# A change to a kernel

A Trainium2 kernel in Tile for eight cores. Each change is traced through the code before it is run; then its result is given, and at the end why.

## The reference

~~~python
import numpy as np
import jax
import jax.numpy as jnp
def _softmax(x, axis=-1):
    return jax.nn.softmax(x, axis=axis)
def _gelu(x):
    return jax.nn.gelu(x, approximate=True)
def _silu(x):
    return jax.nn.silu(x)
def _sigmoid(x):
    return jax.nn.sigmoid(x)
def _layernorm(x, axis=-1, eps=1e-05):
    m = jnp.mean(x, axis=axis, keepdims=True)
    v = jnp.var(x, axis=axis, keepdims=True)
    return (x - m) / jnp.sqrt(v + eps)
def _scatter_add(tgt, idx, src, axis=0):
    return tgt.at[idx].add(src)
def _segment_sum(src, seg, n):
    return jax.ops.segment_sum(src, seg, n)
kernel_name = 'mk_xattn_ffn_d1_seqx_r2_340537'
def setup_float32(seed: int=0):
    np.random.seed(seed)
    _w = jnp.asarray
    def _rec_inputs():
        import jax
        import jax.numpy as jnp
        _rk = jax.random.key(0)
        x = -0.000125 + 0.9999 * jax.random.normal(jax.random.fold_in(_rk, 1), (8, 512, 2048), jnp.float32)
        _lenS = 512 - jax.random.randint(jax.random.fold_in(_rk, 7), (8,), 0, max(1, 512 // 4) + 1, jnp.int32)
        _lenS2 = 512 - jax.random.randint(jax.random.fold_in(_rk, 8), (8,), 0, max(1, 512 // 4) + 1, jnp.int32)
        _ctx_4096P = jax.random.normal(jax.random.fold_in(_rk, 11), (8, 16, 2048), jnp.float32)
        _ctx_4096c = jax.random.dirichlet(jax.random.fold_in(_rk, 511), 0.3 * jnp.ones((16,), jnp.float32), (8, 512))
        _ctx_4096t = jnp.einsum('bsk,bkd->bsd', _ctx_4096c, _ctx_4096P)
        _ctx_4096t = _ctx_4096t * jax.lax.rsqrt(jnp.mean(jnp.square(_ctx_4096t)) + 1e-12) * 0.953939
        ctx_4096 = -1.52775e-05 + 0.999936 * (_ctx_4096t + 0.3 * jax.random.normal(jax.random.fold_in(_rk, 611), (8, 512, 2048), jnp.float32))
        return (x, ctx_4096)
    x, ctx_4096 = _rec_inputs()
    def _L0_xattn_setup():
        import jax, jax.numpy as jnp
        import numpy as np
        H = 8
        C = 2
        def _autocorrelation(Q, K, V):
            B, L, D = Q.shape
            d = D // H
            q = Q.reshape(B, L, H, d).transpose(0, 2, 1, 3)
            k = K.reshape(B, L, H, d).transpose(0, 2, 1, 3)
            v = V.reshape(B, L, H, d).transpose(0, 2, 1, 3)
            qf = jnp.fft.fft(q, axis=2)
            kf = jnp.fft.fft(k, axis=2)
            corr = jnp.fft.ifft(qf * jnp.conj(kf), axis=2).real
            topk = int(C * np.log(L))
            w, idx = jax.lax.top_k(corr.transpose(0, 1, 3, 2), topk)
            w = jax.nn.softmax(w, axis=-1)
            pos = jnp.arange(L)[:, None]
            out = jnp.zeros_like(v)
            for i in range(topk):
                g = jnp.minimum(idx[:, :, None, :, i] + pos, L - 1)
                out = out + w[:, :, None, :, i] * jnp.take_along_axis(v, g, axis=2)
            return out.transpose(0, 2, 1, 3).reshape(B, L, D)
        key = jax.random.key(0)
        k1, k2, k3 = jax.random.split(key, 3)
        B, L, D = (16, 256, 2048)
        Q = jax.random.normal(k1, (B, L, D), dtype=jnp.float32)
        K = jax.random.normal(k2, (B, L, D), dtype=jnp.float32)
        V = jax.random.normal(k3, (B, L, D), dtype=jnp.float32)
        return {'Q': Q, 'K': K, 'V': V}
    _L0_xattn_all = _L0_xattn_setup()
    _L0_xattn_in = {k: v for k, v in _L0_xattn_all.items() if k in ()}
    del _L0_xattn_all
    def _L0_ffn_setup():
        import jax, jax.numpy as jnp
        import numpy as np
        key = jax.random.key(0)
        k = jax.random.split(key, 6)
        x = jax.random.normal(k[0], (4, 1024, 2048), jnp.float32)
        W = jax.random.normal(k[1], (2048, 2048), jnp.float32) * 0.02
        bias = jax.random.normal(k[2], (2048,), jnp.float32) * 0.02
        A = jax.random.normal(k[3], (16, 16, 2048), jnp.float32) * 0.02
        Bf = jax.random.normal(k[4], (16, 2048, 16), jnp.float32) * 0.02
        coeffs = jax.random.uniform(k[5], (16,), jnp.float32)
        scales = jnp.full((16,), 0.5, jnp.float32)
        return {'x': x, 'W': W, 'bias': bias, 'A': A, 'Bf': Bf, 'coeffs': coeffs, 'scales': scales}
    _L0_ffn_all = _L0_ffn_setup()
    _L0_ffn_in = {k: v for k, v in _L0_ffn_all.items() if k in ('W', 'bias', 'A', 'Bf', 'coeffs', 'scales')}
    del _L0_ffn_all
    return {'x': x, 'ctx_4096': ctx_4096, 'L0_ffn_W': _L0_ffn_in['W'], 'L0_ffn_bias': _L0_ffn_in['bias'], 'L0_ffn_A': _L0_ffn_in['A'], 'L0_ffn_Bf': _L0_ffn_in['Bf'], 'L0_ffn_coeffs': _L0_ffn_in['coeffs'], 'L0_ffn_scales': _L0_ffn_in['scales']}
def reference_float32(x, ctx_4096, L0_ffn_W, L0_ffn_bias, L0_ffn_A, L0_ffn_Bf, L0_ffn_coeffs, L0_ffn_scales):
    import jax
    import jax.numpy as jnp
    def _L0_xattn_ref(Q, K, V):
        import jax, jax.numpy as jnp
        import numpy as np
        H = 8
        C = 2
        def _autocorrelation(Q, K, V):
            B, L, D = Q.shape
            d = D // H
            q = Q.reshape(B, L, H, d).transpose(0, 2, 1, 3)
            k = K.reshape(B, L, H, d).transpose(0, 2, 1, 3)
            v = V.reshape(B, L, H, d).transpose(0, 2, 1, 3)
            qf = jnp.fft.fft(q, axis=2)
            kf = jnp.fft.fft(k, axis=2)
            corr = jnp.fft.ifft(qf * jnp.conj(kf), axis=2).real
            topk = int(C * np.log(L))
            w, idx = jax.lax.top_k(corr.transpose(0, 1, 3, 2), topk)
            w = jax.nn.softmax(w, axis=-1)
            pos = jnp.arange(L)[:, None]
            out = jnp.zeros_like(v)
            for i in range(topk):
                g = jnp.minimum(idx[:, :, None, :, i] + pos, L - 1)
                out = out + w[:, :, None, :, i] * jnp.take_along_axis(v, g, axis=2)
            return out.transpose(0, 2, 1, 3).reshape(B, L, D)
        return _autocorrelation(Q, K, V)
    def _L0_ffn_ref(x, W, bias, A, Bf, coeffs, scales):
        import jax, jax.numpy as jnp
        import numpy as np
        out = jnp.einsum('bsd,od->bso', x, W) + bias
        xa = jnp.einsum('bsd,erd->ebsr', x, A)
        w = coeffs * scales
        upd = jnp.einsum('ebsr,eor,e->bso', xa, Bf, w)
        return out + upd
    x = x + _L0_xattn_ref(_layernorm(x, axis=-1), ctx_4096, ctx_4096)
    x = x + _L0_ffn_ref(_layernorm(x, axis=-1), L0_ffn_W, L0_ffn_bias, L0_ffn_A, L0_ffn_Bf, L0_ffn_coeffs, L0_ffn_scales)
    return x
_drawn_inputs = setup_float32
def setup_float32(seed=0):
    import zlib
    import numpy as np
    out = dict(_drawn_inputs(seed))
    spreads = {'L0_ffn_scales': (0.5, 0.6)}
    factors = {'L0_ffn_bias': 4.778, 'L0_ffn_coeffs': 2.712}
    for name, (base, spread) in spreads.items():
        noise = np.random.default_rng([zlib.crc32(name.encode()), seed]).standard_normal(out[name].shape)
        drawn = base * np.exp(spread * noise) if base else spread * noise
        out[name] = jnp.asarray(drawn.astype(out[name].dtype))
    for name, factor in factors.items():
        out[name] = (out[name] * factor).astype(out[name].dtype)
    return out
def setup_inputs():
    return {k: jnp.asarray(v).astype(jnp.bfloat16) for k, v in setup_float32(0).items()}
def reference(**inputs):
    out = reference_float32(**{k: v.astype(jnp.float32) for k, v in inputs.items()})
    return jax.tree.map(lambda v: v.astype(jnp.bfloat16), out)
~~~

## The kernel

This version passes the check below.

~~~python
import numpy as np
import concourse.bass as bass
import concourse.tile as tile
from concourse import mybir
from concourse.libnrt import (
    PhysicalAddress,
    get_dma_mask_from_physical,
    logical_to_physical_core_id,
)
BF = mybir.dt.bfloat16
FH = mybir.dt.float16
F32 = mybir.dt.float32
OP = mybir.AluOpType
ACT = mybir.ActivationFunctionType
ENG = mybir.EngineType
GROUPS = [list(range(8))]
P = 128
CORES = ("core_a", "core_b", "hbm")
def input_shard_spec():
    return {
        "x": (CORES, None, None),
        "ctx_4096": (CORES, None, None),
        "L0_ffn_W": (CORES, None),
        "L0_ffn_Bf": (None, CORES, None),
    }
def _bases():
    s = 1 / np.sqrt(512.0)
    ph = np.arange(256)[:, None] - 255.5
    ks = np.concatenate([[256], np.arange(1, 256)])[None, :]
    kn = 2 * np.arange(256)[None, :] + 1
    FC = s * np.cos(2 * np.pi * ks * ph / 512)
    FC[:, 0] = 0
    FS = s * np.sin(2 * np.pi * ks * ph / 512)
    NC = s * np.cos(2 * np.pi * kn * ph / 1024)
    NS = s * np.sin(2 * np.pi * kn * ph / 1024)
    KC = FC.copy()
    KC[:, 0] = 1 / 1024.0
    KC[0, 0] += 0.25
    KCo = np.zeros((128, 128))
    KCo[0, 0] = -0.25
    Dk = 2 * NC.sum(0)
    KN = NC.copy()
    KN[0] -= Dk / 2
    KNo = np.zeros((128, 256))
    KNo[0] = Dk / 2
    tau = np.concatenate([np.arange(256), 511 - np.arange(256)])[None, :]
    wr = np.where(ks.T == 256, 1.0, 2.0)
    c, sn = np.cos(2 * np.pi * ks.T * tau / 512), np.sin(2 * np.pi * ks.T * tau / 512)
    IC, IS = wr * c, -2 * sn
    GC, GS = 0.5 * wr * c, -sn
    GS[0] = 1.0
    HC = np.cos(2 * np.pi * kn.T * tau / 1024)
    HS = -np.sin(2 * np.pi * kn.T * tau / 1024)
    fold = lambda m: m.reshape(2, 128, -1).transpose(1, 0, 2).reshape(128, -1)
    fwd = np.concatenate([fold(m) for m in (FC, FS, KC, NS, KN, NC)] + [KCo, KNo], 1)
    inv = np.concatenate([fold(m) for m in (IC, IS, GC, GS, HC, HS)], 1)
    eye = np.eye(128)
    eyes = np.concatenate([eye, eye, eye, -eye, eye[::-1]], 1)
    return (a.astype(np.float16) for a in (fwd, inv, eyes))
def kernel(tc, ins, outs):
    nc = tc.nc
    x, ctx = ins["x"], ins["ctx_4096"]
    out = outs[0]
    fwd_np, inv_np, eyes_np = _bases()
    fwd_d = nc.inline_tensor(fwd_np, name="fwd_basis")
    inv_d = nc.inline_tensor(inv_np, name="inv_basis")
    eyes_d = nc.inline_tensor(eyes_np, name="eyes")
    NFW = fwd_np.shape[1]
    land = nc.dram_tensor("land", [4, 2, 8, P, 1024], BF)
    from contextlib import ExitStack
    with ExitStack() as es:
        pool = lambda name, bufs=1, **k: es.enter_context(tc.sbuf_pool(name=name, bufs=bufs, **k))
        const = pool("const")
        keep = pool("keep")
        small = pool("small", 4)
        ps2 = es.enter_context(tc.psum_pool(name="ps2", bufs=2))
        ps1 = es.enter_context(tc.psum_pool(name="ps1", bufs=2))
        xt = keep.tile([P, 4, 2048], BF, name="xt")
        x2 = xt[:].bitcast(FH)
        wall = keep.tile([P, 8, 16, 256], BF, name="wall")
        st2 = keep.tile([P, 4, 4, 6], F32, name="st2")
        mv1 = keep.tile([P, 4, 3], F32, name="mv1")
        fwd = const.tile([P, NFW], FH, name="fwd")
        inv = const.tile([P, 6, 2, 512], FH, name="inv")
        eyes = const.tile([P, 640], FH, name="eyes")
        eyeb = const.tile([P, 2, P], BF, name="eyeb")
        xi = const.tile([P, 2], mybir.dt.int32, name="xi")
        ki = const.tile([P, 2, 4], mybir.dt.int32, name="ki")
        bt = const.tile([P, 2, 256], BF, name="bt")
        mids = ExitStack()
        mid = mids.enter_context(tc.sbuf_pool(name="mid", bufs=1))
        dbl = mids.enter_context(tc.sbuf_pool(name="dbl", bufs=2))
        earlys = ExitStack()
        early = earlys.enter_context(tc.sbuf_pool(name="early", bufs=1))
        nc.gpsimd.iota(xi[:], pattern=[[-P, 2]], base=511, channel_multiplier=-1)
        nc.gpsimd.iota(ki[:], pattern=[[-P * 4, 2], [1, 4]], base=2044, channel_multiplier=-4)
        at = bass.IndirectOffsetOnAxis
        for j in range(2):
            nc.sync.dma_start(out=xt[:, j, :], in_=x[0, j * P : (j + 1) * P, :])
            nc.gpsimd.indirect_dma_start(out=xt[:, 2 + j, :], out_offset=None, in_=x[0], in_offset=at(ap=xi[:, j : j + 1], axis=0))
        nc.scalar.dma_start(out=fwd[:], in_=fwd_d[:, :])
        kts = []
        for c in range(4):
            kt = dbl.tile([P, 4, 512], BF, name="kt")
            for j in range(2):
                nc.scalar.dma_start(out=kt[:, j, :], in_=ctx[0, j * P : (j + 1) * P, c * 512 : (c + 1) * 512])
                nc.gpsimd.indirect_dma_start(
                    out=kt[:, 2 + j, :],
                    out_offset=None,
                    in_=ctx[0].rearrange("r (c f) -> (r c) f", c=4),
                    in_offset=at(ap=ki[:, j, c : c + 1], axis=0),
                )
            kts.append(kt)
        nc.sync.dma_start(out=eyes[:], in_=eyes_d[:, :])
        nc.sync.dma_start(out=inv[:], in_=inv_d[:, :].rearrange("p (m t f) -> p m t f", m=6, t=2))
        wsl = early.tile([P, 2, 2048], BF, name="wsl")
        al = early.tile([P, 2, 2048], BF, name="al")
        bfl = early.tile([P, 2, 256], BF, name="bfl")
        cw = small.tile([P, 2, 2], BF, name="cw")
        wmine = early.tile([P, 16, 256], BF, name="wmine")
        W, A, Bf = ins["L0_ffn_W"], ins["L0_ffn_A"], ins["L0_ffn_Bf"]
        nc.gpsimd.dma_start(out=wsl[:], in_=W[:, :].rearrange("(h p) d -> p h d", p=P))
        nc.gpsimd.dma_start(out=al[:], in_=A[:, :, :].rearrange("e r d -> (e r) d").rearrange("(h p) d -> p h d", p=P))
        for h in range(2):
            nc.sync.dma_start(
                out=bfl[:, h, :].rearrange("p (e r) -> p e r", e=16),
                in_=Bf[:, h * P : (h + 1) * P, :].rearrange("e o r -> o e r"),
            )
            for i, nm in enumerate(("L0_ffn_coeffs", "L0_ffn_scales")):
                src = ins[nm][h * 8 : (h + 1) * 8].unsqueeze(1).unsqueeze(2).to_broadcast([8, 16, 1])
                nc.sync.dma_start(out=cw[:, h, i : i + 1], in_=src)
        nc.vector.tensor_copy(eyeb[:, 0, :], eyes[:, 0:P])
        nc.vector.tensor_copy(eyeb[:, 1, :], eyes[:, 512:640])
        wv = small.tile([P, 2], F32, name="wv")
        nc.vector.tensor_tensor(out=wv[:], in0=cw[:, :, 0], in1=cw[:, :, 1], op=OP.mult)
        for g in range(2):
            pt = ps1.tile([P, 2, P], BF, name="pt", tag="corr")
            for h in range(2):
                nc.tensor.transpose(pt[:, h, :], bfl[:, h, g * P : (g + 1) * P], eyeb[:, 0, :])
            nc.vector.tensor_scalar(out=bt[:, g, :].rearrange("p (h q) -> p h q", h=2), in0=pt[:], scalar1=wv[:, g : g + 1], scalar2=None, op0=OP.mult)
        for j in range(16):
            pw = ps1.tile([P, 256], F32, name="pw", tag="conv")
            ds = slice(j * P, (j + 1) * P)
            for g in range(2):
                nc.tensor.matmul(pw[:], lhsT=al[:, g, ds], rhs=bt[:, g, :], start=(g == 0), stop=False)
            for h in range(2):
                nc.tensor.matmul(pw[:, h * P : (h + 1) * P], lhsT=wsl[:, h, ds], rhs=eyeb[:, 0, :], start=False, stop=(h == 1))
            nc.scalar.copy(wmine[:, j, :], pw[:])
        with tc.collective(replica_groups=GROUPS, shared_outs=[wall[:]], sems=1) as cc:
            inc = cc.remote_dma_broadcast_einops(
                wall[:].rearrange("p r j o -> p r (j o)"),
                wmine[:].rearrange("p j o -> p (j o)"),
                remote_sem=cc.sems[0],
                repeat="R p f -> S p R f",
            )
            cc.wait_inc(cc.sems[0], inc, acquire=[wall[:]])
        eps = const.tile([P, 1], F32, name="eps")
        nc.vector.memset(eps[:], 1e-5)
        def stats_to(mv, st):
            nc.vector.bn_aggr(out=mv[:, 0:2], in_=st)
            nc.scalar.activation(mv[:, 2:3], mv[:, 1:2], ACT.Sqrt, bias=eps[:], scale=1.0)
            nc.vector.reciprocal(mv[:, 2:3], mv[:, 2:3])
        for j in range(4):
            st = small.tile([P, 4, 6], F32, name="st")
            for c in range(4):
                nc.vector.bn_stats(out=st[:, c, :], in_=xt[:, j, c * 512 : (c + 1) * 512])
            stats_to(mv1[:, j], st[:])
        earlys.close()
        lates = ExitStack()
        late = lates.enter_context(tc.sbuf_pool(name="late", bufs=1, reuse_waits="tile"))
        FC, FS, KC, NS, KN, NCW = range(6)
        fb = lambda m, t, f: fwd[:, m * 512 + t * 256 + f * P : m * 512 + t * 256 + (f + 1) * P]
        kco = fwd[:, 3072:3200]
        kno = lambda f: fwd[:, 3200 + f * P : 3200 + (f + 1) * P]
        IC, IS, GC, GS, HC, HS = range(6)
        def dft(dst, m, src, extra=None, extra_src=None):
            ps = ps2.tile([P, 2, 512], F32, name="dftps", tag="a")
            for f in range(2):
                ex = extra(f) if extra else None
                for t in range(2):
                    nc.tensor.matmul(ps[:, f, :], lhsT=fb(m, t, f), rhs=src[:, t, :], start=(t == 0), stop=(t == 1 and ex is None))
                if ex is not None:
                    nc.tensor.matmul(ps[:, f, :], lhsT=ex, rhs=extra_src, start=False, stop=True)
            nc.scalar.copy(dst, ps[:])
        def cmul(dst, ac, as_, bc, bs, n):
            t = late.tile([P, 4, 512], FH, name="cm")[:, 0:n]
            nc.vector.tensor_tensor(out=dst[:, 0], in0=ac, in1=bc, op=OP.mult)
            nc.vector.tensor_tensor(out=t, in0=as_, in1=bs, op=OP.mult)
            nc.vector.tensor_tensor(out=dst[:, 0], in0=dst[:, 0], in1=t, op=OP.add)
            t = late.tile([P, 4, 512], FH, name="cm")[:, 0:n]
            nc.vector.tensor_tensor(out=dst[:, 1], in0=ac, in1=bs, op=OP.mult)
            nc.vector.tensor_tensor(out=t, in0=as_, in1=bc, op=OP.mult)
            nc.vector.tensor_tensor(out=dst[:, 1], in0=dst[:, 1], in1=t, op=OP.subtract)
        for c in range(4):
            cs = slice(c * 512, (c + 1) * 512)
            ke = mid.tile([P, 2, 512], FH, name="ke")
            ko = mid.tile([P, 2, 512], FH, name="ko")
            qe = mid.tile([P, 2, 512], FH, name="qe")
            qo = mid.tile([P, 2, 512], FH, name="qo")
            kt = kts[c]
            xn = mid.tile([P, 4, 512], FH, name="xn")
            for j in range(4):
                nc.vector.tensor_scalar(out=xn[:, j, :], in0=xt[:, j, cs], scalar1=mv1[:, j, 0:1], scalar2=mv1[:, j, 2:3], op0=OP.subtract, op1=OP.mult)
            nc.vector.tensor_tensor(out=ke[:], in0=kt[:, 0:2, :], in1=kt[:, 2:4, :], op=OP.add)
            nc.vector.tensor_tensor(out=ko[:], in0=kt[:, 0:2, :], in1=kt[:, 2:4, :], op=OP.subtract)
            kc = dbl.tile([P, 4, 512], FH, name="kc")
            ks = dbl.tile([P, 4, 512], FH, name="ks")
            dft(kc[:, 0:2], KC, ke, lambda f: kco if f == 0 else None, ko[:, 0, :])
            dft(ks[:, 0:2], FS, ko)
            dft(kc[:, 2:4], KN, ke, kno, ko[:, 0, :])
            dft(ks[:, 2:4], NS, ko)
            nc.vector.tensor_tensor(out=qe[:], in0=xn[:, 0:2, :], in1=xn[:, 2:4, :], op=OP.add)
            nc.vector.tensor_tensor(out=qo[:], in0=xn[:, 0:2, :], in1=xn[:, 2:4, :], op=OP.subtract)
            qc = mid.tile([P, 2, 512], FH, name="qc")
            qs = mid.tile([P, 2, 512], FH, name="qs")
            dft(qc[:], FC, qe)
            dft(qs[:], FS, qo)
            S = dbl.tile([P, 2, 2, 512], FH, name="S")
            cmul(S, qc[:], qs[:], kc[:, 0:2], ks[:, 0:2], 2)
            wf = late.tile([P, 4, 512], FH, name="wf")
            for ct in range(4):
                tsl = slice(ct * P, (ct + 1) * P)
                cp = ps1.tile([P, 512], F32, name="cp", tag="corr")
                for i in range(4):
                    m, f = divmod(i, 2)
                    nc.tensor.matmul(cp[:], lhsT=S[:, m, f, tsl], rhs=inv[:, IC + m, f, :], start=(i == 0), stop=(i == 3))
                m8 = small.tile([P, 8], F32, name="m8")
                n8 = small.tile([P, 8], F32, name="n8")
                nm = small.tile([P, 2], F32, name="nm")
                rest = mid.tile([P, 512], F32, name="rest")
                ex = dbl.tile([P, 512], FH, name="ex")
                wt = dbl.tile([P, 512], FH, name="wt")
                dd = dbl.tile([P, 512], FH, name="dd")
                nc.vector.max(out=m8[:], in_=cp[:])
                nc.vector.tensor_scalar(out=nm[:, 0:1], in0=m8[:, 0:1], scalar1=-1.0, scalar2=None, op0=OP.mult)
                nc.scalar.activation(ex[:], cp[:], ACT.Exp, bias=nm[:, 0:1], scale=1.0)
                nc.vector.match_replace(out=rest[:], in_to_replace=m8[:], in_values=cp[:], imm_value=-3.0e38)
                nc.vector.max(out=n8[:], in_=rest[:])
                nc.vector.scalar_tensor_tensor(out=wt[:], in0=cp[:], scalar=n8[:, 3:4], in1=ex[:], op0=OP.is_ge, op1=OP.mult, accum_out=nm[:, 1:2])
                nc.vector.reciprocal(nm[:, 1:2], nm[:, 1:2])
                nc.gpsimd.tensor_scalar(out=dd[:], in0=eyes[:, 0:512], scalar1=nm[:, 1:2], scalar2=None, op0=OP.mult)
                wp = ps1.tile([P, 4, P], F32, name="wp", tag="corr")
                for t in range(2):
                    o2 = wp[:, 2 * t : 2 * t + 2, :]
                    nc.tensor.matmul(o2, lhsT=wt[:, t * P : (t + 1) * P], rhs=dd[:, 0:256], start=True, stop=False)
                    nc.tensor.matmul(o2, lhsT=wt[:, 256 + t * P : 256 + (t + 1) * P], rhs=dd[:, 256:512], start=False, stop=True)
                nc.scalar.copy(wf[:, :, tsl], wp[:])
            wfr = wf[:].rearrange("p (t e) c -> p e t c", e=2)
            wc = late.tile([P, 4, 512], FH, name="wc")
            ws = late.tile([P, 4, 512], FH, name="ws")
            dft(wc[:, 0:2], FC, wfr[:, 0])
            dft(ws[:, 0:2], FS, wfr[:, 1])
            dft(wc[:, 2:4], NCW, wfr[:, 0])
            dft(ws[:, 2:4], NS, wfr[:, 1])
            pr = late.tile([P, 2, 4, 512], FH, name="pr")
            cmul(pr, kc[:], ks[:], wc[:], ws[:], 4)
            nc.gpsimd.tensor_copy(pr[0:1, 1, 0, :], kc[0:1, 0, :])
            for l in range(4):
                ls = slice(l * P, (l + 1) * P)
                cv = ps1.tile([P, 512], F32, name="cv", tag="conv")
                nc.tensor.matmul(cv[:], lhsT=eyeb[:, 0, :], rhs=xt[:, l, cs], start=True, stop=False)
                for i, (m, q, f) in enumerate((m, q, f) for q in (0, 2) for m in range(2) for f in range(2)):
                    nc.tensor.matmul(cv[:], lhsT=inv[:, GC + q + m, f, ls], rhs=pr[:, m, q + f, :], start=False, stop=(i == 7))
                nc.scalar.copy(x2[:, l, cs], cv[:])
                nc.vector.bn_stats(out=st2[:, l, c, :], in_=cv[:])
        lates.close()
        mids.close()
        work = pool("work", 2, reuse_waits="tile")
        bias = work.tile([P, 2048], BF, name="bias")
        nc.sync.dma_start(out=bias[:], in_=ins["L0_ffn_bias"][:].partition_broadcast(P))
        with tc.collective(replica_groups=GROUPS, shared_outs=[land[:]], sems=8) as cc:
            for l in range(4):
                mv = small.tile([P, 3], F32, name="mv2")
                stats_to(mv, st2[:, l])
                xb = work.tile([P, 2048], BF, name="xb")
                nc.vector.tensor_scalar(out=xb[:], in0=x2[:, l, :], scalar1=mv[:, 0:1], scalar2=mv[:, 2:3], op0=OP.subtract, op1=OP.mult)
                nc.gpsimd.tensor_tensor(out=x2[:, l, :], in0=x2[:, l, :], in1=bias[:], op=OP.add)
                xT = work.tile([P, 16, P], BF, name="xT")
                flip = l // 2
                lo = l if not flip else 5 - l
                for h in range(2):
                    tp = ps2.tile([P, 8, P], F32, name="tp", tag="a")
                    for j in range(8):
                        js = slice((h * 8 + j) * P, (h * 8 + j + 1) * P)
                        nc.tensor.matmul(tp[:, j, :], lhsT=xb[:, js], rhs=eyeb[:, flip, :], start=True, stop=True)
                    nc.scalar.copy(xT[:, h * 8 : h * 8 + 8, :], tp[:])
                for oh in range(2):
                    ob = work.tile([P, 1024], BF, name="ob")
                    for o2 in range(2):
                        oc = oh * 2 + o2
                        fp = ps1.tile([P, 512], F32, name="fp", tag="conv")
                        for j in range(16):
                            nc.tensor.matmul(fp[:].rearrange("p (r o) -> p r o", r=2), lhsT=xT[:, j, :], rhs=wall[:, 2 * oc : 2 * oc + 2, j, :], start=(j == 0), stop=(j == 15 and not flip))
                        res, dst = x2[:, l, oc * 512 : (oc + 1) * 512], ob[:, o2 * 512 : (o2 + 1) * 512]
                        if flip:
                            nc.tensor.matmul(fp[:], lhsT=eyes[:, 512:640], rhs=res, start=False, stop=True)
                            nc.vector.tensor_copy(dst, fp[:])
                        else:
                            nc.vector.tensor_tensor(out=dst, in0=fp[:], in1=res, op=OP.add)
                    sem = cc.sems[l * 2 + oh]
                    for arm in tc.SwitchCoreId([ENG.Pool, ENG.SP], n=128):
                        r = arm.logical % 8
                        base = arm.logical - r
                        phys = lambda q: logical_to_physical_core_id(base + q, arm.node_id_4, trn_type="TRN2")
                        if r == 0:
                            if l == 0 and oh == 0:
                                cc.wait_entry_barrier(synchronizes=[land[:]])
                            tot = sum(bin(get_dma_mask_from_physical(phys(q), arm.pa.phys)).count("1") for q in range(1, 8))
                            nc.sync.dma_start(out=out[0, lo * P : (lo + 1) * P, oh * 1024 : (oh + 1) * 1024], in_=ob[:])
                            cc.wait_inc(sem, tot, acquire=[land[l, oh]])
                            for q in range(1, 8):
                                nc.sync.dma_start(out=out[q, lo * P : (lo + 1) * P, oh * 1024 : (oh + 1) * 1024], in_=land[l, oh, q])
                        else:
                            dp = PhysicalAddress.from_phys(phys(0), node_id=arm.node_id_4)
                            cc.remote_dma(
                                land[l, oh, r],
                                ob[:],
                                remote_sem=sem,
                                pid=dp.pnc,
                                routing_id=dp.rid,
                                dma_engine_mask=get_dma_mask_from_physical(arm.pa.phys, dp.phys),
                            )
~~~

## The check

Each version is built for the chip and then run in the instruction-level simulator with its race detector on. The run must end, and the outputs must be finite and agree with the reference within bounds. A version can fail by a data race, a semaphore race, a deadlock, NaN or inf, wrong values, a read of memory that it has not written, or a refusal by the build. The simulator fills memory that was never written with NaN and refuses most reads of bytes that still belong to an earlier tile. Tile gives a tile its slot at its first write; tiles of one tag take their slots in the order in which the code first writes them, while other ready work may be reordered; a deadlock over slots is found when the kernel is built.

## Change 1, to the kernel above

~~~diff
--- before.py
+++ after.py
@@ -45,12 +45,12 @@
     KNo[0] = Dk / 2
     tau = np.concatenate([np.arange(256), 511 - np.arange(256)])[None, :]
     wr = np.where(ks.T == 256, 1.0, 2.0)
-    c, sn = np.cos(2 * np.pi * ks.T * tau / 512), np.sin(2 * np.pi * ks.T * tau / 512)
-    IC, IS = wr * c, -2 * sn
-    GC, GS = 0.5 * wr * c, -sn
+    IC, IS = wr * np.cos(2 * np.pi * ks.T * tau / 512), -2 * np.sin(2 * np.pi * ks.T * tau / 512)
+    l = np.arange(512)[None, :]
+    GC, GS = 0.5 * wr * np.cos(2 * np.pi * ks.T * l / 512), -np.sin(2 * np.pi * ks.T * l / 512)
     GS[0] = 1.0
-    HC = np.cos(2 * np.pi * kn.T * tau / 1024)
-    HS = -np.sin(2 * np.pi * kn.T * tau / 1024)
+    HC = np.cos(2 * np.pi * kn.T * l / 1024)
+    HS = -np.sin(2 * np.pi * kn.T * l / 1024)
     fold = lambda m: m.reshape(2, 128, -1).transpose(1, 0, 2).reshape(128, -1)
     fwd = np.concatenate([fold(m) for m in (FC, FS, KC, NS, KN, NC)] + [KCo, KNo], 1)
     inv = np.concatenate([fold(m) for m in (IC, IS, GC, GS, HC, HS)], 1)
@@ -60,6 +60,7 @@
 def kernel(tc, ins, outs):
     nc = tc.nc
     x, ctx = ins["x"], ins["ctx_4096"]
+    W, A, Bf = ins["L0_ffn_W"], ins["L0_ffn_A"], ins["L0_ffn_Bf"]
     out = outs[0]
     fwd_np, inv_np, eyes_np = _bases()
     fwd_d = nc.inline_tensor(fwd_np, name="fwd_basis")
@@ -73,101 +74,53 @@
         const = pool("const")
         keep = pool("keep")
         small = pool("small", 4)
-        ps2 = es.enter_context(tc.psum_pool(name="ps2", bufs=2))
-        ps1 = es.enter_context(tc.psum_pool(name="ps1", bufs=2))
+        pss = ExitStack()
+        ps2 = pss.enter_context(tc.psum_pool(name="ps2", bufs=2))
+        ps1 = pss.enter_context(tc.psum_pool(name="ps1", bufs=2))
+        mids = ExitStack()
+        mid = mids.enter_context(tc.sbuf_pool(name="mid", bufs=1))
+        dbl = mids.enter_context(tc.sbuf_pool(name="dbl", bufs=2))
         xt = keep.tile([P, 4, 2048], BF, name="xt")
         x2 = xt[:].bitcast(FH)
-        wall = keep.tile([P, 8, 16, 256], BF, name="wall")
-        st2 = keep.tile([P, 4, 4, 6], F32, name="st2")
-        mv1 = keep.tile([P, 4, 3], F32, name="mv1")
+        wall = keep.tile([P, 8, 16, 256], FH, name="wall")
+        wmine = keep.tile([P, 16, 256], FH, name="wmine")
         fwd = const.tile([P, NFW], FH, name="fwd")
         inv = const.tile([P, 6, 2, 512], FH, name="inv")
         eyes = const.tile([P, 640], FH, name="eyes")
         eyeb = const.tile([P, 2, P], BF, name="eyeb")
+        bt = const.tile([P, 2, 256], FH, name="bt")
+        eps = const.tile([P, 1], F32, name="eps")
         xi = const.tile([P, 2], mybir.dt.int32, name="xi")
         ki = const.tile([P, 2, 4], mybir.dt.int32, name="ki")
-        bt = const.tile([P, 2, 256], BF, name="bt")
-        mids = ExitStack()
-        mid = mids.enter_context(tc.sbuf_pool(name="mid", bufs=1))
-        dbl = mids.enter_context(tc.sbuf_pool(name="dbl", bufs=2))
-        earlys = ExitStack()
-        early = earlys.enter_context(tc.sbuf_pool(name="early", bufs=1))
+        s1 = const.tile([P, 4, 4], F32, name="s1")
+        s2 = const.tile([P, 4, 4], F32, name="s2")
+        mv1 = const.tile([P, 4, 2], F32, name="mv1")
+        rs1 = const.tile([P, 4], F32, name="rs1")
+        nc.gpsimd.iota(ki[:], pattern=[[-P * 4, 2], [1, 4]], base=2044, channel_multiplier=-4)
         nc.gpsimd.iota(xi[:], pattern=[[-P, 2]], base=511, channel_multiplier=-1)
-        nc.gpsimd.iota(ki[:], pattern=[[-P * 4, 2], [1, 4]], base=2044, channel_multiplier=-4)
         at = bass.IndirectOffsetOnAxis
-        for j in range(2):
-            nc.sync.dma_start(out=xt[:, j, :], in_=x[0, j * P : (j + 1) * P, :])
-            nc.gpsimd.indirect_dma_start(out=xt[:, 2 + j, :], out_offset=None, in_=x[0], in_offset=at(ap=xi[:, j : j + 1], axis=0))
-        nc.scalar.dma_start(out=fwd[:], in_=fwd_d[:, :])
-        kts = []
-        for c in range(4):
+        def load_ctx(c):
             kt = dbl.tile([P, 4, 512], BF, name="kt")
             for j in range(2):
-                nc.scalar.dma_start(out=kt[:, j, :], in_=ctx[0, j * P : (j + 1) * P, c * 512 : (c + 1) * 512])
+                nc.sync.dma_start(out=kt[:, j, :], in_=ctx[0, j * P : (j + 1) * P, c * 512 : (c + 1) * 512])
                 nc.gpsimd.indirect_dma_start(
                     out=kt[:, 2 + j, :],
                     out_offset=None,
                     in_=ctx[0].rearrange("r (c f) -> (r c) f", c=4),
                     in_offset=at(ap=ki[:, j, c : c + 1], axis=0),
                 )
-            kts.append(kt)
+            return kt
+        kts = [load_ctx(0)]
+        nc.scalar.dma_start(out=fwd[:], in_=fwd_d[:, :])
+        for j in range(2):
+            nc.sync.dma_start(out=xt[:, j, :], in_=x[0, j * P : (j + 1) * P, :])
+            nc.gpsimd.indirect_dma_start(out=xt[:, 2 + j, :], out_offset=None, in_=x[0], in_offset=at(ap=xi[:, j : j + 1], axis=0))
         nc.sync.dma_start(out=eyes[:], in_=eyes_d[:, :])
-        nc.sync.dma_start(out=inv[:], in_=inv_d[:, :].rearrange("p (m t f) -> p m t f", m=6, t=2))
-        wsl = early.tile([P, 2, 2048], BF, name="wsl")
-        al = early.tile([P, 2, 2048], BF, name="al")
-        bfl = early.tile([P, 2, 256], BF, name="bfl")
-        cw = small.tile([P, 2, 2], BF, name="cw")
-        wmine = early.tile([P, 16, 256], BF, name="wmine")
-        W, A, Bf = ins["L0_ffn_W"], ins["L0_ffn_A"], ins["L0_ffn_Bf"]
-        nc.gpsimd.dma_start(out=wsl[:], in_=W[:, :].rearrange("(h p) d -> p h d", p=P))
-        nc.gpsimd.dma_start(out=al[:], in_=A[:, :, :].rearrange("e r d -> (e r) d").rearrange("(h p) d -> p h d", p=P))
-        for h in range(2):
-            nc.sync.dma_start(
-                out=bfl[:, h, :].rearrange("p (e r) -> p e r", e=16),
-                in_=Bf[:, h * P : (h + 1) * P, :].rearrange("e o r -> o e r"),
-            )
-            for i, nm in enumerate(("L0_ffn_coeffs", "L0_ffn_scales")):
-                src = ins[nm][h * 8 : (h + 1) * 8].unsqueeze(1).unsqueeze(2).to_broadcast([8, 16, 1])
-                nc.sync.dma_start(out=cw[:, h, i : i + 1], in_=src)
+        nc.sync.dma_start(out=inv[:, 0:2], in_=inv_d[:, 0:2048].rearrange("p (m t f) -> p m t f", m=2, t=2))
+        kts.append(load_ctx(1))
+        nc.vector.memset(eps[:], 1e-5)
         nc.vector.tensor_copy(eyeb[:, 0, :], eyes[:, 0:P])
         nc.vector.tensor_copy(eyeb[:, 1, :], eyes[:, 512:640])
-        wv = small.tile([P, 2], F32, name="wv")
-        nc.vector.tensor_tensor(out=wv[:], in0=cw[:, :, 0], in1=cw[:, :, 1], op=OP.mult)
-        for g in range(2):
-            pt = ps1.tile([P, 2, P], BF, name="pt", tag="corr")
-            for h in range(2):
-                nc.tensor.transpose(pt[:, h, :], bfl[:, h, g * P : (g + 1) * P], eyeb[:, 0, :])
-            nc.vector.tensor_scalar(out=bt[:, g, :].rearrange("p (h q) -> p h q", h=2), in0=pt[:], scalar1=wv[:, g : g + 1], scalar2=None, op0=OP.mult)
-        for j in range(16):
-            pw = ps1.tile([P, 256], F32, name="pw", tag="conv")
-            ds = slice(j * P, (j + 1) * P)
-            for g in range(2):
-                nc.tensor.matmul(pw[:], lhsT=al[:, g, ds], rhs=bt[:, g, :], start=(g == 0), stop=False)
-            for h in range(2):
-                nc.tensor.matmul(pw[:, h * P : (h + 1) * P], lhsT=wsl[:, h, ds], rhs=eyeb[:, 0, :], start=False, stop=(h == 1))
-            nc.scalar.copy(wmine[:, j, :], pw[:])
-        with tc.collective(replica_groups=GROUPS, shared_outs=[wall[:]], sems=1) as cc:
-            inc = cc.remote_dma_broadcast_einops(
-                wall[:].rearrange("p r j o -> p r (j o)"),
-                wmine[:].rearrange("p j o -> p (j o)"),
-                remote_sem=cc.sems[0],
-                repeat="R p f -> S p R f",
-            )
-            cc.wait_inc(cc.sems[0], inc, acquire=[wall[:]])
-        eps = const.tile([P, 1], F32, name="eps")
-        nc.vector.memset(eps[:], 1e-5)
-        def stats_to(mv, st):
-            nc.vector.bn_aggr(out=mv[:, 0:2], in_=st)
-            nc.scalar.activation(mv[:, 2:3], mv[:, 1:2], ACT.Sqrt, bias=eps[:], scale=1.0)
-            nc.vector.reciprocal(mv[:, 2:3], mv[:, 2:3])
-        for j in range(4):
-            st = small.tile([P, 4, 6], F32, name="st")
-            for c in range(4):
-                nc.vector.bn_stats(out=st[:, c, :], in_=xt[:, j, c * 512 : (c + 1) * 512])
-            stats_to(mv1[:, j], st[:])
-        earlys.close()
-        lates = ExitStack()
-        late = lates.enter_context(tc.sbuf_pool(name="late", bufs=1, reuse_waits="tile"))
         FC, FS, KC, NS, KN, NCW = range(6)
         fb = lambda m, t, f: fwd[:, m * 512 + t * 256 + f * P : m * 512 + t * 256 + (f + 1) * P]
         kco = fwd[:, 3072:3200]
@@ -182,33 +135,35 @@
                 if ex is not None:
                     nc.tensor.matmul(ps[:, f, :], lhsT=ex, rhs=extra_src, start=False, stop=True)
             nc.scalar.copy(dst, ps[:])
-        def cmul(dst, ac, as_, bc, bs, n):
-            t = late.tile([P, 4, 512], FH, name="cm")[:, 0:n]
-            nc.vector.tensor_tensor(out=dst[:, 0], in0=ac, in1=bc, op=OP.mult)
-            nc.vector.tensor_tensor(out=t, in0=as_, in1=bs, op=OP.mult)
-            nc.vector.tensor_tensor(out=dst[:, 0], in0=dst[:, 0], in1=t, op=OP.add)
-            t = late.tile([P, 4, 512], FH, name="cm")[:, 0:n]
-            nc.vector.tensor_tensor(out=dst[:, 1], in0=ac, in1=bs, op=OP.mult)
-            nc.vector.tensor_tensor(out=t, in0=as_, in1=bc, op=OP.mult)
-            nc.vector.tensor_tensor(out=dst[:, 1], in0=dst[:, 1], in1=t, op=OP.subtract)
-        for c in range(4):
-            cs = slice(c * 512, (c + 1) * 512)
+        def cmul(dst, tmp, ac, as_, bc, bs):
+            tt = nc.vector.tensor_tensor
+            tt(out=dst[:, 0], in0=ac, in1=bc, op=OP.mult)
+            tt(out=tmp, in0=as_, in1=bs, op=OP.mult)
+            tt(out=dst[:, 0], in0=dst[:, 0], in1=tmp, op=OP.add)
+            tt(out=dst[:, 1], in0=ac, in1=bs, op=OP.mult)
+            tt(out=tmp, in0=as_, in1=bc, op=OP.mult)
+            tt(out=dst[:, 1], in0=dst[:, 1], in1=tmp, op=OP.subtract)
+        K, Q = [None] * 4, [None] * 4
+        def stage_k(c):
+            kt = kts[c]
             ke = mid.tile([P, 2, 512], FH, name="ke")
             ko = mid.tile([P, 2, 512], FH, name="ko")
-            qe = mid.tile([P, 2, 512], FH, name="qe")
-            qo = mid.tile([P, 2, 512], FH, name="qo")
-            kt = kts[c]
-            xn = mid.tile([P, 4, 512], FH, name="xn")
-            for j in range(4):
-                nc.vector.tensor_scalar(out=xn[:, j, :], in0=xt[:, j, cs], scalar1=mv1[:, j, 0:1], scalar2=mv1[:, j, 2:3], op0=OP.subtract, op1=OP.mult)
-            nc.vector.tensor_tensor(out=ke[:], in0=kt[:, 0:2, :], in1=kt[:, 2:4, :], op=OP.add)
-            nc.vector.tensor_tensor(out=ko[:], in0=kt[:, 0:2, :], in1=kt[:, 2:4, :], op=OP.subtract)
+            nc.gpsimd.tensor_tensor(out=ke[:], in0=kt[:, 0:2, :], in1=kt[:, 2:4, :], op=OP.add)
+            nc.gpsimd.tensor_tensor(out=ko[:], in0=kt[:, 0:2, :], in1=kt[:, 2:4, :], op=OP.subtract)
             kc = dbl.tile([P, 4, 512], FH, name="kc")
             ks = dbl.tile([P, 4, 512], FH, name="ks")
             dft(kc[:, 0:2], KC, ke, lambda f: kco if f == 0 else None, ko[:, 0, :])
             dft(ks[:, 0:2], FS, ko)
             dft(kc[:, 2:4], KN, ke, kno, ko[:, 0, :])
             dft(ks[:, 2:4], NS, ko)
+            K[c] = kc, ks
+        def stage_q(c):
+            cs = slice(c * 512, (c + 1) * 512)
+            xn = mid.tile([P, 4, 512], FH, name="xn")
+            qe = mid.tile([P, 2, 512], FH, name="qe")
+            qo = mid.tile([P, 2, 512], FH, name="qo")
+            for j in range(4):
+                nc.vector.tensor_scalar(out=xn[:, j, :], in0=xt[:, j, cs], scalar1=mv1[:, j, 0:1], scalar2=rs1[:, j : j + 1], op0=OP.subtract, op1=OP.mult)
             nc.vector.tensor_tensor(out=qe[:], in0=xn[:, 0:2, :], in1=xn[:, 2:4, :], op=OP.add)
             nc.vector.tensor_tensor(out=qo[:], in0=xn[:, 0:2, :], in1=xn[:, 2:4, :], op=OP.subtract)
             qc = mid.tile([P, 2, 512], FH, name="qc")
@@ -216,7 +171,12 @@
             dft(qc[:], FC, qe)
             dft(qs[:], FS, qo)
             S = dbl.tile([P, 2, 2, 512], FH, name="S")
-            cmul(S, qc[:], qs[:], kc[:, 0:2], ks[:, 0:2], 2)
+            kc, ks = K[c]
+            cm = mid.tile([P, 2, 512], FH, name="cq")
+            cmul(S, cm[:], qc[:], qs[:], kc[:, 0:2], ks[:, 0:2])
+            Q[c] = S
+        def stage_b(c):
+            S = Q[c]
             wf = late.tile([P, 4, 512], FH, name="wf")
             for ct in range(4):
                 tsl = slice(ct * P, (ct + 1) * P)
@@ -230,7 +190,7 @@
                 rest = mid.tile([P, 512], F32, name="rest")
                 ex = dbl.tile([P, 512], FH, name="ex")
                 wt = dbl.tile([P, 512], FH, name="wt")
-                dd = dbl.tile([P, 512], FH, name="dd")
+                wn = dbl.tile([P, 512], FH, name="wn")
                 nc.vector.max(out=m8[:], in_=cp[:])
                 nc.vector.tensor_scalar(out=nm[:, 0:1], in0=m8[:, 0:1], scalar1=-1.0, scalar2=None, op0=OP.mult)
                 nc.scalar.activation(ex[:], cp[:], ACT.Exp, bias=nm[:, 0:1], scale=1.0)
@@ -238,13 +198,17 @@
                 nc.vector.max(out=n8[:], in_=rest[:])
                 nc.vector.scalar_tensor_tensor(out=wt[:], in0=cp[:], scalar=n8[:, 3:4], in1=ex[:], op0=OP.is_ge, op1=OP.mult, accum_out=nm[:, 1:2])
                 nc.vector.reciprocal(nm[:, 1:2], nm[:, 1:2])
-                nc.gpsimd.tensor_scalar(out=dd[:], in0=eyes[:, 0:512], scalar1=nm[:, 1:2], scalar2=None, op0=OP.mult)
-                wp = ps1.tile([P, 4, P], F32, name="wp", tag="corr")
+                nc.scalar.mul(wn[:], wt[:], nm[:, 1:2])
+                wp = ps1.tile([P, 4, P], F32, name="wp", tag="conv")
                 for t in range(2):
                     o2 = wp[:, 2 * t : 2 * t + 2, :]
-                    nc.tensor.matmul(o2, lhsT=wt[:, t * P : (t + 1) * P], rhs=dd[:, 0:256], start=True, stop=False)
-                    nc.tensor.matmul(o2, lhsT=wt[:, 256 + t * P : 256 + (t + 1) * P], rhs=dd[:, 256:512], start=False, stop=True)
+                    nc.tensor.matmul(o2, lhsT=wn[:, t * P : (t + 1) * P], rhs=eyes[:, 0:256], start=True, stop=False)
+                    nc.tensor.matmul(o2, lhsT=wn[:, 256 + t * P : 256 + (t + 1) * P], rhs=eyes[:, 256:512], start=False, stop=True)
                 nc.scalar.copy(wf[:, :, tsl], wp[:])
+            return wf
+        def stage_c(c, wf):
+            cs = slice(c * 512, (c + 1) * 512)
+            kc, ks = K[c]
             wfr = wf[:].rearrange("p (t e) c -> p e t c", e=2)
             wc = late.tile([P, 4, 512], FH, name="wc")
             ws = late.tile([P, 4, 512], FH, name="ws")
@@ -253,50 +217,139 @@
             dft(wc[:, 2:4], NCW, wfr[:, 0])
             dft(ws[:, 2:4], NS, wfr[:, 1])
             pr = late.tile([P, 2, 4, 512], FH, name="pr")
-            cmul(pr, kc[:], ks[:], wc[:], ws[:], 4)
+            cm = late.tile([P, 4, 512], FH, name="cm")
+            cmul(pr, cm[:], kc[:], ks[:], wc[:], ws[:])
             nc.gpsimd.tensor_copy(pr[0:1, 1, 0, :], kc[0:1, 0, :])
             for l in range(4):
                 ls = slice(l * P, (l + 1) * P)
+                src = l if l < 2 else 5 - l
                 cv = ps1.tile([P, 512], F32, name="cv", tag="conv")
-                nc.tensor.matmul(cv[:], lhsT=eyeb[:, 0, :], rhs=xt[:, l, cs], start=True, stop=False)
+                nc.tensor.matmul(cv[:], lhsT=eyeb[:, l // 2, :], rhs=xt[:, src, cs], start=True, stop=False)
                 for i, (m, q, f) in enumerate((m, q, f) for q in (0, 2) for m in range(2) for f in range(2)):
                     nc.tensor.matmul(cv[:], lhsT=inv[:, GC + q + m, f, ls], rhs=pr[:, m, q + f, :], start=False, stop=(i == 7))
-                nc.scalar.copy(x2[:, l, cs], cv[:])
-                nc.vector.bn_stats(out=st2[:, l, c, :], in_=cv[:])
+                sq = dbl.tile([P, 512], FH, name="sq")
+                yield nc.scalar.activation(sq[:], cv[:], ACT.Square, accum_out=s2[:, l, c : c + 1]), l, cv
+        def c_out(c, gen):
+            cs = slice(c * 512, (c + 1) * 512)
+            for _, l, cv in gen:
+                nc.scalar.activation(x2o[:, l, cs], cv[:], ACT.Identity, accum_out=s1[:, l, c : c + 1])
+        stage_k(0)
+        for j in range(4):
+            if j < 2:
+                st = small.tile([P, 4, 6], F32, name="st")
+                for c in range(4):
+                    nc.vector.bn_stats(out=st[:, c, :], in_=xt[:, j, c * 512 : (c + 1) * 512])
+                nc.vector.bn_aggr(out=mv1[:, j, :], in_=st[:])
+            else:
+                sm = small.tile([P, 2], F32, name="sm")
+                jk = mid.tile([P, 2048], FH, name="jk")
+                nc.scalar.activation(jk[:], xt[:, j, :], ACT.Square, accum_out=sm[:, 1:2])
+                nc.scalar.activation(jk[:], xt[:, j, :], ACT.Identity, accum_out=sm[:, 0:1])
+                nc.vector.tensor_scalar(out=sm[:], in0=sm[:], scalar1=1 / 2048.0, scalar2=None, op0=OP.mult)
+                nc.vector.tensor_copy(mv1[:, j, 0:1], sm[:, 0:1])
+                nc.vector.tensor_tensor(out=mv1[:, j, 1:2], in0=sm[:, 0:1], in1=sm[:, 0:1], op=OP.mult)
+                nc.vector.tensor_tensor(out=mv1[:, j, 1:2], in0=sm[:, 1:2], in1=mv1[:, j, 1:2], op=OP.subtract)
+        nc.scalar.activation(rs1[:], mv1[:, :, 1], ACT.Sqrt, bias=eps[:], scale=1.0)
+        nc.vector.reciprocal(rs1[:], rs1[:])
+        stage_q(0)
+        earlys = ExitStack()
+        early = earlys.enter_context(tc.sbuf_pool(name="early", bufs=1))
+        wa = early.tile([P, 4, 2048], BF, name="wa")
+        bfl = small.tile([P, 2, 256], BF, name="bfl", bufs=1)
+        cw = small.tile([P, 2, 2], BF, name="cw", bufs=1)
+        wv = small.tile([P, 2], F32, name="wv", bufs=1)
+        wm = small.tile([P, 4], F32, name="wm", bufs=1)
+        nc.sync.dma_start(out=wa[:, 0:2, :], in_=W[:, :].rearrange("(h p) d -> p h d", p=P))
+        nc.sync.dma_start(out=wa[:, 2:4, :], in_=A[:, :, :].rearrange("e r d -> (e r) d").rearrange("(h p) d -> p h d", p=P))
+        for h in range(2):
+            nc.sync.dma_start(
+                out=bfl[:, h, :].rearrange("p (e r) -> p e r", e=16),
+                in_=Bf[:, h * P : (h + 1) * P, :].rearrange("e o r -> o e r"),
+            )
+            for i, nm in enumerate(("L0_ffn_coeffs", "L0_ffn_scales")):
+                src = ins[nm][h * 8 : (h + 1) * 8].unsqueeze(1).unsqueeze(2).to_broadcast([8, 16, 1])
+                nc.sync.dma_start(out=cw[:, h, i : i + 1], in_=src)
+        nc.sync.dma_start(out=inv[:, 2:6], in_=inv_d[:, 2048:6144].rearrange("p (m t f) -> p m t f", m=4, t=2))
+        nc.vector.tensor_tensor(out=wv[:], in0=cw[:, :, 0], in1=cw[:, :, 1], op=OP.mult)
+        wac = wa[:].bitcast(FH)
+        for i in range(4):
+            jk = mid.tile([P, 2048], FH, name="jk")
+            nc.scalar.activation(jk[:], wa[:, i, :], ACT.Identity, accum_out=wm[:, i : i + 1])
+        nc.vector.tensor_scalar(out=wm[:], in0=wm[:], scalar1=1 / 2048.0, scalar2=None, op0=OP.mult)
+        for i in range(4):
+            nc.vector.tensor_scalar(out=wac[:, i, :], in0=wa[:, i, :], scalar1=wm[:, i : i + 1], scalar2=None, op0=OP.subtract)
+        for g in range(2):
+            pt = ps1.tile([P, 2, P], BF, name="pt", tag="corr")
+            for h in range(2):
+                nc.tensor.transpose(pt[:, h, :], bfl[:, h, g * P : (g + 1) * P], eyeb[:, 0, :])
+            nc.vector.tensor_scalar(out=bt[:, g, :].rearrange("p (h q) -> p h q", h=2), in0=pt[:], scalar1=wv[:, g : g + 1], scalar2=None, op0=OP.mult)
+        for j in range(0, 16, 4):
+            pw = ps2.tile([P, 4, 256], F32, name="pw", tag="a")
+            for k in range(4):
+                ds = slice((j + k) * P, (j + k + 1) * P)
+                for g in range(2):
+                    nc.tensor.matmul(pw[:, k, :], lhsT=wac[:, 2 + g, ds], rhs=bt[:, g, :], start=(g == 0), stop=False)
+                for h in range(2):
+                    nc.tensor.matmul(pw[:, k, h * P : (h + 1) * P], lhsT=wac[:, h, ds], rhs=eyes[:, 0:P], start=False, stop=(h == 1))
+            nc.scalar.copy(wmine[:, j : j + 4, :], pw[:])
+        with tc.collective(replica_groups=GROUPS, shared_outs=[wall[:]], sems=1) as cc:
+            inc = cc.remote_dma_broadcast_einops(
+                wall[:].rearrange("p r j o -> p r (j o)"),
+                wmine[:].rearrange("p j o -> p (j o)"),
+                remote_sem=cc.sems[0],
+                repeat="R p f -> S p R f",
+            )
+            cc.wait_inc(cc.sems[0], inc, acquire=[wall[:]])
+        earlys.close()
+        lates = ExitStack()
+        late = lates.enter_context(tc.sbuf_pool(name="late", bufs=1, reuse_waits="tile"))
+        x2o = x2
+        wfs = [None] * 4
+        wfs[0] = stage_b(0)
+        for c in range(4):
+            if c < 3:
+                if c > 0:
+                    kts.append(load_ctx(c + 1))
+                stage_k(c + 1)
+                stage_q(c + 1)
+            c_out(c, stage_c(c, wfs[c]))
+            if c < 3:
+                wfs[c + 1] = stage_b(c + 1)
         lates.close()
         mids.close()
+        pss.close()
         work = pool("work", 2, reuse_waits="tile")
-        bias = work.tile([P, 2048], BF, name="bias")
+        psx = es.enter_context(tc.psum_pool(name="psx", bufs=2, reuse_waits="tile"))
+        psf = es.enter_context(tc.psum_pool(name="psf", bufs=4, reuse_waits="tile"))
+        bias = work.tile([P, 2048], BF, name="bias", bufs=1)
         nc.sync.dma_start(out=bias[:], in_=ins["L0_ffn_bias"][:].partition_broadcast(P))
         with tc.collective(replica_groups=GROUPS, shared_outs=[land[:]], sems=8) as cc:
             for l in range(4):
-                mv = small.tile([P, 3], F32, name="mv2")
-                stats_to(mv, st2[:, l])
-                xb = work.tile([P, 2048], BF, name="xb")
-                nc.vector.tensor_scalar(out=xb[:], in0=x2[:, l, :], scalar1=mv[:, 0:1], scalar2=mv[:, 2:3], op0=OP.subtract, op1=OP.mult)
-                nc.gpsimd.tensor_tensor(out=x2[:, l, :], in0=x2[:, l, :], in1=bias[:], op=OP.add)
-                xT = work.tile([P, 16, P], BF, name="xT")
-                flip = l // 2
-                lo = l if not flip else 5 - l
+                mv = small.tile([P, 4], F32, name="mv2")
+                nc.vector.reduce_sum(mv[:, 0:1], s1[:, l, :], axis=mybir.AxisListType.X)
+                nc.vector.reduce_sum(mv[:, 1:2], s2[:, l, :], axis=mybir.AxisListType.X)
+                nc.vector.tensor_scalar(out=mv[:, 0:2], in0=mv[:, 0:2], scalar1=1 / 2048.0, scalar2=None, op0=OP.mult)
+                nc.vector.tensor_tensor(out=mv[:, 2:3], in0=mv[:, 0:1], in1=mv[:, 0:1], op=OP.mult)
+                nc.vector.tensor_tensor(out=mv[:, 2:3], in0=mv[:, 1:2], in1=mv[:, 2:3], op=OP.subtract)
+                nc.scalar.activation(mv[:, 3:4], mv[:, 2:3], ACT.Sqrt, bias=eps[:], scale=1.0)
+                nc.vector.reciprocal(mv[:, 3:4], mv[:, 3:4])
+                xT = work.tile([P, 16, P], FH, name="xT")
                 for h in range(2):
-                    tp = ps2.tile([P, 8, P], F32, name="tp", tag="a")
+                    tp = psx.tile([P, 8, P], FH, name="tp")
                     for j in range(8):
                         js = slice((h * 8 + j) * P, (h * 8 + j + 1) * P)
-                        nc.tensor.matmul(tp[:, j, :], lhsT=xb[:, js], rhs=eyeb[:, flip, :], start=True, stop=True)
+                        nc.tensor.transpose(tp[:, j, :], x2[:, l, js], eyes[:, 0:P])
                     nc.scalar.copy(xT[:, h * 8 : h * 8 + 8, :], tp[:])
+                xb = work.tile([P, 2048], FH, name="xb")
+                nc.gpsimd.tensor_tensor(out=xb[:], in0=x2[:, l, :], in1=bias[:], op=OP.add)
                 for oh in range(2):
                     ob = work.tile([P, 1024], BF, name="ob")
                     for o2 in range(2):
                         oc = oh * 2 + o2
-                        fp = ps1.tile([P, 512], F32, name="fp", tag="conv")
+                        fp = psf.tile([P, 512], F32, name="fp")
                         for j in range(16):
-                            nc.tensor.matmul(fp[:].rearrange("p (r o) -> p r o", r=2), lhsT=xT[:, j, :], rhs=wall[:, 2 * oc : 2 * oc + 2, j, :], start=(j == 0), stop=(j == 15 and not flip))
-                        res, dst = x2[:, l, oc * 512 : (oc + 1) * 512], ob[:, o2 * 512 : (o2 + 1) * 512]
-                        if flip:
-                            nc.tensor.matmul(fp[:], lhsT=eyes[:, 512:640], rhs=res, start=False, stop=True)
-                            nc.vector.tensor_copy(dst, fp[:])
-                        else:
-                            nc.vector.tensor_tensor(out=dst, in0=fp[:], in1=res, op=OP.add)
+                            nc.tensor.matmul(fp[:].rearrange("p (r o) -> p r o", r=2), lhsT=xT[:, j, :], rhs=wall[:, 2 * oc : 2 * oc + 2, j, :], start=(j == 0), stop=(j == 15))
+                        nc.vector.scalar_tensor_tensor(out=ob[:, o2 * 512 : (o2 + 1) * 512], in0=fp[:], scalar=mv[:, 3:4], in1=xb[:, oc * 512 : (oc + 1) * 512], op0=OP.mult, op1=OP.add)
                     sem = cc.sems[l * 2 + oh]
                     for arm in tc.SwitchCoreId([ENG.Pool, ENG.SP], n=128):
                         r = arm.logical % 8
@@ -306,10 +359,10 @@
                             if l == 0 and oh == 0:
                                 cc.wait_entry_barrier(synchronizes=[land[:]])
                             tot = sum(bin(get_dma_mask_from_physical(phys(q), arm.pa.phys)).count("1") for q in range(1, 8))
-                            nc.sync.dma_start(out=out[0, lo * P : (lo + 1) * P, oh * 1024 : (oh + 1) * 1024], in_=ob[:])
+                            nc.sync.dma_start(out=out[0, l * P : (l + 1) * P, oh * 1024 : (oh + 1) * 1024], in_=ob[:])
                             cc.wait_inc(sem, tot, acquire=[land[l, oh]])
                             for q in range(1, 8):
-                                nc.sync.dma_start(out=out[q, lo * P : (lo + 1) * P, oh * 1024 : (oh + 1) * 1024], in_=land[l, oh, q])
+                                nc.sync.dma_start(out=out[q, l * P : (l + 1) * P, oh * 1024 : (oh + 1) * 1024], in_=land[l, oh, q])
                         else:
                             dp = PhysicalAddress.from_phys(phys(0), node_id=arm.node_id_4)
                             cc.remote_dma(
~~~

### Trace

1. Hunks in order.
- `_bases`: the columns of GC, GS, HC, HS go from `tau` to natural `l`; IC, IS keep `tau`.
- Set-up: `wall`, `wmine`, `bt` become FH; `wmine` moves to `keep`; `s1`, `s2`, `mv1` [P,4,2] and `rs1` are new; `ps1`/`ps2` get their own stack.
- Loads: `load_ctx(c)` fills tag `kt`; `inv` is loaded in two halves.
- `cmul` takes its temporary; stages k, q, b, c become functions; `dd` becomes `wn`; `wp` moves to tag `conv`.
- Stage c: `src = l if l < 2 else 5 - l`, a flip by `eyeb[:, l // 2, :]`, Square into `sq`, and Identity into `x2o`.
- Weight preparation follows `stage_q(0)`: `wa`, centred `wac`, `pw` on tag `a`.
- Tail: transposes of raw `x2`, `xb`, one `scalar_tensor_tensor`; natural row `l` in the output.

2. Does the row order agree? `xi[p,j]` is 511 - 128j - p, so `xt[:,2]` holds rows 511..384 and `xt[:,3]` rows 383..256. Natural block l=2 is rows 256..383, the partition reversal of `xt[:,3]`; l=3 is the reversal of `xt[:,2]`. `src` gives 3 and 2, and `eyeb[:,1]` is the reversed identity. `inv` columns for `ls` are natural too, and the store uses `l * P`. The indices agree.

3. Space. Bytes per partition: `xt` 16384, `wall` 65536, `wmine` 8192, `fwd` 6912, `inv` 12288, `eyes` 1280, `eyeb` 512, `bt` 1024: 112128. `mid`: ke, ko, qe, qo, qc, qs, cq, rest at 2048 each, xn and jk at 4096: 24576. `dbl`: two of (kt, kc, ks, S at 4096; ex, wt, wn, sq at 1024): 40960. `late`: wf, wc, ws, cm at 4096, pr 8192: 24576. The sum is 202240; small tiles add about 2.5 KB. About 208 KiB (212992) is usable by the Trainium skill's SBUF page, so it fits by roughly 8 KB. PSUM: tag `a` 2 slots of 2 banks, `corr` 2, `conv` 2: eight. Later `psx` 2 and `psf` 4: six.

4. Slots. `kts[0]`, `kts[1]` fill both `kt` slots; at c=1 `load_ctx(2)` takes the slot of kt0, last read in `stage_k(0)`. K0 and K1 are live at c=0; K2 at c=1 reuses K0's slot after `stage_c(0)` has been written out in code. `wf` has one slot, and `stage_b(c+1)` follows the reads of `stage_c(c)`. No trip asks for a slot whose release comes later in the code.

5. Is `x2o` safe in place? `x2 = xt[:].bitcast(FH)` and `x2o = x2`, so `x2o[:, l, cs]` is exactly the bytes of `xt[:, l, cs]`. The generator is run by hand for c=0.
- l=0: the matmul reads `xt[:,0,cs]`; yield; Identity writes `x2[:,0,cs]`.
- l=1: the same with block 1.
- l=2: the matmul reads `xt[:,3,cs]`; Square; yield; Identity writes `x2[:,2,cs]`.
- The generator resumes with l=3, `src` = 2: the matmul reads `xt[:,2,cs]`, which l=2 has just replaced.

The `for` in `c_out` finishes its body before it asks for the next item, so the write is earlier in program order. Tile orders the later read after that write, so this is no race; the value read is the new one on every schedule. Block 3's residual is then the FP16 bit pattern of x2 rows 256..383, read as BF16. The middle trips c=1, 2 and the last, c=3, repeat it in their own columns. No line copies block 2 aside.

6. What numbers come out? FP16 1.0 is 0x3C00, which as BF16 is 2^-7. FP16 3.75 is 0x4380, BF16 256. FP16 4.0 is 0x4400, BF16 512; 6.0 is 0x4600, BF16 8192; 7.5 is 0x4780, BF16 65536. A finite FP16 below these sizes never becomes a BF16 NaN. The block has 128 × 512 values per c and core, each x (deviation near 1) plus a weighted ctx value (deviation near 1). Magnitudes of 4 and more are therefore present in number on each core.

7. Where do these land first? `cv` for l=3 holds, say, 512 plus an attention term of a few units. The next instruction is `nc.scalar.activation(sq[:], cv[:], ACT.Square, accum_out=s2[:, l, c : c + 1])` and `sq` is `FH`. 512² is 262144, above the largest FP16, 65504. The write overflows to inf. In the intended flow a value near 8 squares to 64, so only the corrupted block does this. `sq` is never read afterwards, yet inf has turned up on the way. The Trainium skill says the accumulator adds fp32 results, so `s2` itself may stay finite.

8. Does inf also reach memory that is used? `x2o[:, 3, cs]` is FP16 too: a block-2 value of 7.5 or more becomes 65536 and overflows. With ctx rows of unequal concentration such a value is possible among 2.1 million, but not certain. If it occurs, `s1` is inf and `mv[:, 2:3]` NaN. If not, rows 384..511 are finite and plainly wrong.

9. The weight path, briefly. `wm` is the row sum over 2048 divided by 2048; `wac` subtracts it in place, element by element at equal width, through a tracked bitcast. Centring W and A over d takes the place of subtracting the mean from x2, and `mv[:, 3:4]` scales the product afterwards. `bt`, `eyes` and `wac` are all FP16. In `pw`, k=0 and k=1 share a bank; k=1's `start=True` clears bits only after k=0's four matmuls, and matmuls finish in program order. `wmine` holds d on partitions, matching `wall`.

10. The tail. `tp` is FP16 like `x2` and `eyes`, one bank. `scalar_tensor_tensor` has one PSUM tensor (`fp`) and one in SBUF (`xb`), legal for VectorE. GpSimd's elementwise work is all in SBUF: `ke`, `ko`, `xb`, `pr`. `eps` is written by memset before the first Sqrt. `s1` and `s2` have all sixteen columns written by stage c.

11. Collectives. `wall` is written by one broadcast and waited for with `inc`; `wmine` in `keep` outlives it. The second collective keeps its eight semaphores, one per (l, oh), with counts unchanged. No fault is found here that would be met before step 5's.

12. Weighing. The overwritten block 2 is certain on every schedule and spoils block 3. Its first visible effect is the Square into FP16 `sq`, which overflows wherever the x2 under the misread exceeds about 3.75; the wrong output rows come much later, at the comparison. The forecast is an inf on the way; wrong values are the second choice if a scratch inf is let through.

Verdict before the run: it produces NaN or inf (chance of passing: 3 in 100).

### Result

The version produced NaN or inf.

~~~text
concourse.bass_interp.WorkerFailure: Worker process crashed during simulation: 3 (exit code 1), 6 (exit code 1)
Worker 3 raised bass_rust.NonfiniteError: xt_115 has 1 nonfinite elements, 0.0003814697265625%
(The other workers' errors are in this exception's `raised`, and on stderr.)
~~~

## Why change 1 failed

Another version passed the same check. Against the failing version:

~~~diff
--- before.py
+++ after.py
@@ -232,7 +232,7 @@
         def c_out(c, gen):
             cs = slice(c * 512, (c + 1) * 512)
             for _, l, cv in gen:
-                nc.scalar.activation(x2o[:, l, cs], cv[:], ACT.Identity, accum_out=s1[:, l, c : c + 1])
+                nc.scalar.activation(x2o[:, l if l < 2 else 5 - l, cs], cv[:], ACT.Identity, accum_out=s1[:, l, c : c + 1])
         stage_k(0)
         for j in range(4):
             if j < 2:
@@ -338,10 +338,10 @@
                     tp = psx.tile([P, 8, P], FH, name="tp")
                     for j in range(8):
                         js = slice((h * 8 + j) * P, (h * 8 + j + 1) * P)
-                        nc.tensor.transpose(tp[:, j, :], x2[:, l, js], eyes[:, 0:P])
+                        nc.tensor.transpose(tp[:, j, :], x2[:, l if l < 2 else 5 - l, js], eyes[:, 0:P])
                     nc.scalar.copy(xT[:, h * 8 : h * 8 + 8, :], tp[:])
                 xb = work.tile([P, 2048], FH, name="xb")
-                nc.gpsimd.tensor_tensor(out=xb[:], in0=x2[:, l, :], in1=bias[:], op=OP.add)
+                nc.gpsimd.tensor_tensor(out=xb[:], in0=x2[:, l if l < 2 else 5 - l, :], in1=bias[:], op=OP.add)
                 for oh in range(2):
                     ob = work.tile([P, 1024], BF, name="ob")
                     for o2 in range(2):
~~~

`c_out` writes `x2o[:, l, cs]`, while `stage_c` reads `xt[:, src, cs]` with `src = 5 - l` for l of 2 and 3, and `x2o` is `xt` viewed as FP16. At l=2 block 3 is read and block 2 is written. At l=3 block 2 is read, already holding FP16 results, and its bits are taken as BF16. Tile keeps that program order, so this is no race.

An FP16 7.5 is 0x4780, which as BF16 is 65536. Identity then writes it into FP16 block 3, where it exceeds 65504 and becomes inf. That needs a magnitude of 7.5 or more, which fits one bad element and two crashed workers.

The percentage is 1/262144, and 128 × 2048 is 262144: the size of `x2[:, l, :]`, which the GpSimd bias add reads. A transpose operand has 16384 elements, a `cs` slice 65536. The report therefore likely comes from that add at l=3.

The repair writes l=2 into block 3 and l=3 into block 2, each just after its own read. Transpose and add use the same index. This cures it. In the earlier kernel each l read and wrote its own block.

The deciding facts, the two block indices over shared bytes, come from the code. A chip would be harmed too: rows 384..511 would get a garbage residual.

The trace in hindsight. Step 5 decided it, by running the generator past the yield at l=2 and finding that l=3 reads the replaced block.

Step 12 is false in "first visible effect is the Square into FP16 `sq`". The message names `xt_115`, so the reported inf is the one that step 8 held only possible. Step 7's arithmetic for `sq` stands, but no line reads `sq` and the message shown does not report it.

Step 8 is false in "`s1` is inf and `mv[:, 2:3]` NaN". The ScalarE table page has the accumulator add fp32 results, so 65536 leaves `s1` finite, as step 7 had allowed for `s2`.

The result settles step 8's doubt whether a value of 7.5 or more occurs. The space sum of 202240 and the bit patterns of step 6 recount correctly. Step 1 is loose in "two halves": `inv` is loaded as two and then four of its six matrices, which changes nothing here.

To carry over. When a loop that updates a buffer in place starts to read a permuted block, run it over the swapped pair and check that each write lands on a block whose last read has passed. Where the buffer is also viewed in another dtype, work out what the misread bits become.
